# A change to a kernel

A Trainium2 kernel in raw Bass. Each change is traced through the code before it is run; then its result is given, and at the end why.

## The inputs

From the reference program:

~~~python
kernel_name = 'mk_seq_postln_d2_jaxref_r8_1966e7'
~~~

The reference program's inputs, by name, type and shape:

~~~text
L0_attn_x: float32 [16, 256, 128]
L0_attn_wq: float32 [128, 128]
L0_attn_wk: float32 [128, 128]
L0_attn_wv: float32 [128, 128]
L0_attn_wo: float32 [128, 128]
L0_ffn_Wfc_s: float32 [128, 512]
L0_ffn_bfc_s: float32 [512]
L0_ffn_Wproj_s: float32 [512, 128]
L0_ffn_bproj_s: float32 [128]
L0_ffn_Wr: float32 [128, 8]
L0_ffn_Wfc: float32 [8, 128, 512]
L0_ffn_bfc: float32 [8, 512]
L0_ffn_Wproj: float32 [8, 512, 128]
L0_ffn_bproj: float32 [8, 128]
L1_attn_Wq: float32 [128, 1024]
L1_attn_bq: float32 [1024]
L1_attn_Wk: float32 [128, 1024]
L1_attn_bk: float32 [1024]
L1_attn_Wv: float32 [128, 1024]
L1_attn_bv: float32 [1024]
L1_attn_Wo: float32 [1024, 128]
L1_attn_bo: float32 [128]
L1_ffn_ln_gamma: float32 [128]
L1_ffn_ln_beta: float32 [128]
L1_ffn_fc1_q: int32 [128, 512]
L1_ffn_fc1_scales: float32 [1, 512]
L1_ffn_fc1_bias: float32 [512]
L1_ffn_fc2_q: int32 [512, 128]
L1_ffn_fc2_scales: float32 [4, 128]
L1_ffn_fc2_bias: float32 [128]
~~~

## The kernel

This version passes the check below. Parts that the changes do not touch are left out, as marked.

~~~python
from contextlib import ExitStack
import numpy as np
import concourse.bass as bass
from concourse import mybir
F32 = mybir.dt.float32
BF16 = mybir.dt.bfloat16
F16 = mybir.dt.float16
U32 = mybir.dt.uint32
F32R = mybir.dt.float32r
I32 = mybir.dt.int32
ALU = mybir.AluOpType
ACT = mybir.ActivationFunctionType
# ... lines 13 to 15 left out
B, S = 16, 256
N = B * S
NT = N // P
TPB = S // P
# ... lines 20 to 25 left out
NE, HID = 8, 512
EXP = NE + 1
HC = HID // P
H1, DH1 = 16, 64
BLK = 512
# ... lines 31 to 34 left out
UNITS = 12
# ... lines 36 to 45 left out
FRONT = 6
# ... lines 47 to 50 left out
class Batch:
    def __init__(self, quad, rem, of=4, total=B):
        self.quad, self.rem, self.of, self.total = quad, rem, of, total
    def plus(self, k):
        r = self.rem + k
        return Batch(self.quad + r // self.of, r % self.of, self.of, self.total)
    def count(self, per, k=0):
        return self.quad * (self.of * per) + (self.rem * per + k)
    def fixed(self):
        return isinstance(self.quad, int)
    def index(self):
        return self.of * self.quad + self.rem if self.fixed() else None
    def valid(self):
        return not self.fixed() or 0 <= self.index() < self.total
# ... lines 65 to 75 left out
def over_sequences(eng, first, step, end=B + 1):
    for b in range(first, 2):
        step(Batch(b // 4, b % 4))
    loops = (B - 4) // 4
    with eng.Fori(0, loops) as i:
        for r in range(4):
            step(Batch(i, 2 + r).plus(0))
    for b in range(2 + 4 * loops, end):
        step(Batch(b // 4, b % 4))
AHEAD = 4
LATER = {0: 8, 10: 4, 11: 5, 12: 6, 13: 7}
def over_heads(eng, step):
    for b in range(-AHEAD, 2):
        step(Batch(b // 4, b % 4))
    loops = (B - AHEAD - 2) // 4
    with eng.Fori(0, loops) as i:
        for r in range(4):
            step(Batch(i, 2 + r).plus(0))
    for b in range(2 + 4 * loops, B):
        step(Batch(b // 4, b % 4))
# ... lines 96 to 102 left out
def over_pairs(eng, step):
# ... lines 104 to 106 left out
    with eng.Fori(0, loops) as i:
        for k in range(2, 4):
            step(Batch(i, 0, 2, NBLK).plus(k))
    for n in range(2 + 2 * loops, NBLK + 1):
        step(block4(n))
def block4(n):
    return Batch(n // 2, n % 2, 2, NBLK)
def expert(k):
    return (k + 1) % EXP
def build(nc, t):
    ctx = ExitStack()
    with ctx:
# ... lines 119 to 122 left out
        bank = [ctx.enter_context(nc.psum_tensor(f"bank{i}", [P, 512], F32)) for i in range(8)]
        X = sb("X", [P, NT, D])
# ... lines 125 to 224 left out
        beat = sb("beat", [P, UNITS + 1])
        xn = sb("xn", [P, TBK, D])
        with ExitStack() as stage1:
# ... lines 228 to 230 left out
            ET = sb1("ET", [P, UNITS, 512])
            w1 = sb1("w1", [P, EXP, HID])
        with ExitStack() as stage2:
# ... lines 234 to 244 left out
            spare = sb2("spare", [P, 8192 + UNITS * 512 - ARENA2 - 2 * BLK - EXP * HID - 4 * P - HID - ROUTED * TCOLS // 2])
# ... lines 246 to 249 left out
        ET3 = sb("ET3", [P, UNITS, 512])
# ... lines 251 to 257 left out
        probs, ge, wt, sel1, sel2, prb2 = (piece2(NT * NE).rearrange("p (n e) -> p n e", e=NE) for _ in range(6))
# ... lines 259 to 261 left out
        before = piece2(NE * (NT + 1)).rearrange("p (e n) -> p e n", e=NE)
# ... lines 263 to 273 left out
        hidS = pieceH(2 * HC * BLK).rearrange("p (r c t) -> p r c t", r=2, c=HC)
# ... lines 275 to 329 left out
        exp_done = sem("exp_done")
# ... lines 331 to 334 left out
        av_copied = sem("av_copied")
# ... lines 336 to 339 left out
        ln_step = sem("ln_step")
# ... lines 341 to 346 left out
        route_ready = sem("route_ready")
        gate_step = sem("gate_step")
        gate_exp = sem("gate_exp")
        sup_ready = sem("sup_ready")
        sgelu_done = sem("sgelu_done")
        sdown_ready = sem("sdown_ready")
        sacc_done = sem("sacc_done")
        chosen_ready = sem("chosen_ready")
        ranked = sem("ranked")
        slot_step = sem("slot_step")
        lanes_done = sem("lanes_done")
        ids_ready = sem("ids_ready")
        idx_ready = sem("idx_ready")
        tab_ready = sem("tab_ready")
        bias_in = sem("bias_in")
        bpart_step = sem("bpart_step")
        bscr_out = sem("bscr_out")
        brow_in = sem("brow_in")
        table_in = sem("table_in")
        shared_zeroed = sem("shared_zeroed")
        spread_in = sem("spread_in")
        t_xtr = sem("t_xtr")
        t_split = sem("t_split")
        t_up = sem("t_up")
        t_gelu = sem("t_gelu")
        t_tr = sem("t_tr")
        t_hT = sem("t_hT")
        t_down = sem("t_down")
        y_done = sem("y_done")
        c_idx = sem("c_idx")
        c_step = sem("c_step")
        c_rstd = sem("c_rstd")
        c_xn = sem("c_xn")
        c_kept = sem("c_kept")
        c_xT = sem("c_xT")
        c_copied = sem("c_copied")
        x1_out = [sem(f"x1_out{i}") for i in range(4)]
        xs_in = [sem(f"xs_in{i}") for i in range(4)]
        y_out = [sem(f"y_out{i}") for i in range(3)]
        yg_in = [sem(f"yg_in{i}") for i in range(2)]
        xt3_done = sem("xt3_done")
        w_coarse = sem("w_coarse")
        w1_split = sem("w1_split")
        w1_fined = sem("w1_fined")
        xp_done = sem("xp_done")
        w_fine = sem("w_fine")
        wv_fine = sem("wv_fine")
        ones_step = sem("ones_step")
        p3_ready = sem("p3_ready")
        relu_done = sem("relu_done")
        v3_done = sem("v3_done")
        s3_ready = sem("s3_ready")
        s3_taken = sem("s3_taken")
        num_ready = sem("num_ready")
        num_copied = sem("num_copied")
        att3_done = sem("att3_done")
        o3_ready = sem("o3_ready")
        ln3_step = sem("ln3_step")
        rstd3_step = sem("rstd3_step")
        xn3_done = sem("xn3_done")
        fq_in = sem("fq_in")
        deq_step = sem("deq_step")
        pre_step = sem("pre_step")
        prstd_step = sem("prstd_step")
        h_done = sem("h_done")
        bias_step = sem("bias_step")
        base_step = sem("base_step")
        hT_ready = sem("hT_ready")
        hT_copied = sem("hT_copied")
        hT_fine = sem("hT_fine")
        beta_step = sem("beta_step")
        up4_ready = sem("up4_ready")
        silu_done = sem("silu_done")
        down4_ready = sem("down4_ready")
# ... lines 421 to 426 stand in the diff
            def load_block(now):
                b = now.plus(AHEAD + 2)
                if now.fixed() and now.index() < 0:
                    wait(sp, vp_done, b.index() - 3)
                else:
                    sp.wait_ge(sc_ready, now.count(UNITS, UNITS))
                if not b.valid():
                    return
                at = b.count(S)
                src = t["xT"][:, at:at + S] if b.fixed() else t["xT"][:, bass.ds(at, S)]
                sp.dma_start(xb[:, b.rem, :], src).then_inc(xb_in[b.rem], 16)
            sp.dma_start(a0[:, :, :], t["a0"]).then_inc(a0_in, 16)
            load_block(Batch(-2, 2))
            sp.dma_start(rope[:, :, :], t["rope"]).then_inc(rope_in, 16)
            load_block(Batch(-2, 3))
            for dst, name in ((wr, "wr"), (rank, "rank")):
                sp.dma_start(dst[:, :], t[name]).then_inc(wr_in, 16)
            sp.dma_start(brem[:, 0, :], t["ball"]).then_inc(wr_in, 16)
            for dst, name in ((identb, "identb"), (maskb, "maskb"), (identf, "identf")):
                sp.dma_start(dst[:, :], t[name]).then_inc(w_in, 16)
            for lo in (0, 64):
                sp.dma_start(stack[lo + KST:lo + KST + NS, :, 1, :, :].rearrange("p r h t -> p r (h t)"),
                             t["ones"]).then_inc(w_in, 16)
            def step(b):
                nxt, n = b.plus(1), b.plus(AHEAD)
                if nxt.valid():
                    slot = nxt.rem % 2
                    sp.wait_ge(nmt_copied, nxt.count(1, 1))
                    sp.dma_start(maxscr[slot].rearrange("s h t -> (s h) t"),
                                 nmt[0:NS * H0, slot, :]).then_inc(max_out, 16)
                    sp.wait_ge(max_out, nxt.count(16, 16))
                    for q in range(2):
                        row = 64 * q + KST
                        sp.dma_start(stack[row:row + NS, nxt.rem, 0, :, :].rearrange("p (g h) t -> p g (h t)", g=2),
                                     maxscr[slot].rearrange("s (g q h) t -> q s g (h t)", g=2, q=2)[q]
                                     ).then_inc(max_in[nxt.rem], 16)
                if n.valid():
                    slot = n.rem % 2
                    sp.wait_ge(part_step, n.count(3, 3))
                    sp.dma_start(scr[slot].rearrange("i d h t -> (d h) i t"), parts[:, :, :]).then_inc(scr_out, 16)
                    load_block(b)
                    sp.wait_ge(scr_out, n.count(16, 16))
                    for q in range(2):
                        row = 64 * q
                        for m in (3, 2, 1):
                            src = bass.AP(scr.tensor, slot * 2 * NS * DK0 * ROW + q * ROW // 2,
                                          [[ROW, m * DK0], [(2 * NS - m) * DK0 * ROW, 2], [1, ROW // 2]])
                            sp.dma_start(stack[row:row + m * DK0, n.rem, :, :, :].rearrange("p k h t -> p k (h t)"),
                                         src).then_inc(stack_in[n.rem], 16)
                            row += m * DK0
            over_heads(sp, step)
            for dst, name in ((bq, "bq"), (bk, "bk"), (dtab, "dtab"), (fb1, "fb1"), (fs1, "fs1"), (gam, "gam"), (bet, "bet")):
                sp.dma_start(dst[:, :], t[name]).then_inc(w3_in, 16)
            sp.dma_start(wo[:, :, :], t["wo"].rearrange("(c p) n -> p c n", p=P)).then_inc(w3_in, 16)
            for dst, name in ((bv, "bv"), (bo, "bo"), (fb2, "fb2")):
                sp.dma_start(dst[:, :], t[name].partition_broadcast(P)).then_inc(w3_in, 16)
            sp.dma_start(sumb[:, :, :], t["sumb"]).then_inc(bias_in, 16)
            sp.dma_start(moec[:, :], t["moec"]).then_inc(bias_in, 16)
            sp.wait_ge(bpart_step, 5)
            sp.dma_start(bscr.rearrange("s (p n) -> p s n", p=P), bparts[:, :, :]).then_inc(bscr_out, 16)
            sp.wait_ge(bscr_out, 16)
            sp.dma_start(brow[0:NS, :], bscr).then_inc(brow_in, 16)
            sp.wait_ge(shared_zeroed, 1)
            sp.dma_start(shared_row[0:NS, :], bscr[:, NE * (HID + D):]).then_inc(brow_in, 16)
            sp.wait_ge(sc_ready, UNITS * B)
            sp.wait_ge(max_ready, UNITS * B)
            sp.wait_ge(av_ready, 4 * B)
            sp.dma_start(table, t["table"]).then_inc(table_in, 16)
            sp.dma_start(number, t["number"]).then_inc(table_in, 16)
# ... lines 496 to 528 left out
        def _(pe):
# ... lines 530 to 554 left out
            def max_pair(b, p):
                first = max_bank(b, p)
# ... lines 557 to 560 left out
                wait(pe, max_taken, b.count(UNITS, 2 * p - (2 if early(b) else 0)))
# ... lines 562 to 568 left out
                for n in range(len(heads)):
                    for side in range(2):
                        rows, hp = head_rows(pair[side][n], KST)
                        nc.tensor.matmul(bank[first + side][:, n * keys:(n + 1) * keys],
                                         stack[rows, b.rem, 0, hp, q0:q0 + P], stack[rows, b.rem, 1, hp, 0:keys],
                                         start=(n == 0), stop=False, skip_group_check=True)
                for side in range(2):
                    diag = bank[first + side][:, :].rearrange("p (h k) -> p h k", k=keys)[:, :, keys - P:keys]
                    nc.tensor.matmul(diag, identb[:, :], maskb[:, None, :].to_broadcast([P, len(heads), P]),
                                     start=False, stop=True, skip_group_check=True).then_inc(max_ready, 1)
            def score_pair(b, p):
                if p == 0:
                    pe.wait_ge(max_in[b.rem], (b.quad + 1) * 32)
                    if b.fixed() and b.index() == 0:
                        pe.wait_ge(max_taken, 2 * UNITS)
                wait(pe, exp_done, b.count(UNITS, 2 * p))
# ... lines 585 to 599 left out
            def weigh_values(b, g):
                pe.wait_ge(sel_done, b.count(UNITS, 6 * (g // 2) + 5 + g % 2))
                if g == 0:
                    pe.wait_ge(v_copied, b.count(1, 1))
                if g % 2 == 0:
                    wait(pe, av_copied, b.count(2, g // 2 - 1))
                out = bank[4 + g // 2][:, (g % 2) * S:(g % 2 + 1) * S]
                v = V0[:, b.rem]
                for r in range(HG):
                    h = HG * g + r
                    q = slice(VW * r, VW * (r + 1))
                    nc.tensor.matmul(out[q, :], v[:, 0, h, :], ET[:, 3 * g + r // 2, (r % 2) * S:(r % 2 + 1) * S],
                                     start=(g % 2 == 0), stop=False, skip_group_check=True)
                for r in range(HG):
                    h = HG * g + r
                    q = slice(VW * r, VW * (r + 1))
                    last = nc.tensor.matmul(out[q, P:S], v[:, 1, h, :], ET[:, 3 * g + 2, r * P:(r + 1) * P],
                                            start=False, stop=True, skip_group_check=True)
                last.then_inc(av_ready, 1)
            def transpose_values(b, a):
                pe.wait_ge(av_copied, b.count(2, a + 1))
                if a == 0:
                    pe.wait_ge(rope_read, b.plus(5).count(2, 2) if b.plus(5).valid() else 2 * B)
                else:
                    pe.wait_ge(v_copied, b.plus(4).count(1, 1) if b.plus(4).valid() else B)
                    if not b.plus(2).valid():
                        pe.wait_ge(ln_step, b.count(5, -4))
                for g in range(2):
                    for i in range(TPB):
                        at = (i * 2 + g) * P
                        last = nc.tensor.transpose(bank[7 - a][:, at:at + P],
                                                   av0[:, a, g * S + i * P:g * S + (i + 1) * P], identf[:, :])
                last.then_inc(avT_ready, 1)
            def transpose_max(b):
                pe.wait_ge(nm_step, b.count(4, 4))
                wait(pe, ln_step, b.count(5, -14))
# ... lines 636 to 642 left out
            def transpose_att(b):
                pe.wait_ge(att_done, b.count(2, 2))
                wait(pe, xT_copied, b.count(1, 0))
                for i in range(TPB):
                    last = nc.tensor.transpose(bank[7][:, i * P:(i + 1) * P], att0[:, i, :], identf[:, :])
                last.then_inc(attT_ready, 1)
            def out_project(b):
                pe.wait_ge(attT_copied, b.count(1, 1))
                for i in range(TPB):
                    last = nc.tensor.matmul(bank[6][:, i * D:(i + 1) * D], attT0[:, i * P:(i + 1) * P], a0[:, 5, :],
                                            start=True, stop=True)
                last.then_inc(wo_ready, 1)
            def transpose_norm(b):
                pe.wait_ge(xn_done, b.count(1, 1))
                if b.plus(1).valid():
                    pe.wait_ge(att_done, b.count(2, 3))
                else:
                    pe.wait_ge(attT_copied, B)
                for i in range(TPB):
                    last = nc.tensor.transpose(bank[7][:, i * P:(i + 1) * P], xn[:, i, :], identf[:, :])
                last.then_inc(xT_ready, 1)
            def route(first, end):
                if first == 0:
                    pe.wait_ge(wr_in, 48)
                    pe.wait_ge(max_taken, B * UNITS)
                pe.wait_ge(xT_copied, -(-end // TPB))
                for i in range(first, end):
                    last = nc.tensor.matmul(bank[2][:, i * NE:(i + 1) * NE], XT[:, i * P:(i + 1) * P], wr[:, :],
                                            start=True, stop=True)
                return last
            def keep_on(ps, count):
                unit = identb[:, None, :].to_broadcast([P, 4, P])
                for _ in range(count):
                    nc.tensor.matmul(ps[:, :].rearrange("p (r n) -> p r n", r=4), identb[:, :], unit, start=True, stop=True)
            def step(b):
                now, nxt, nxt2, prev, prev2 = b, b.plus(1), b.plus(2), b.plus(-1), b.plus(-2)
                values, n = b.plus(AHEAD - 1), b.plus(AHEAD)
                if b.fixed() and b.index() in (-2, -1):
                    pe.wait_ge(w_in, 80)
                    keep_on(bank[5], 36 if b.index() == -2 else 8)
                if b.fixed() and b.index() == B - 2:
                    pe.wait_ge(max_taken, B * UNITS)
                for p in range(UNITS // 2):
                    if b.fixed() and b.index() >= B - 2:
                        keep_on(bank[3], 2)
                    if now.valid():
                        score_pair(now, p)
                    if nxt2.valid():
                        max_pair(nxt2, p)
                    if p == 0:
                        if nxt.valid():
                            transpose_max(nxt)
                        if prev.valid():
                            weigh_values(prev, 2)
                            weigh_values(prev, 3)
                    if p == 1 and n.valid():
                        project(n)
                    if p == 2:
                        if values.valid():
                            project_values(values)
                        if prev.valid():
                            transpose_values(prev, 0)
                    if p == 3 and prev.valid():
                        transpose_values(prev, 1)
                    if p == 4:
                        if prev2.valid():
                            transpose_norm(prev2)
                        if now.valid():
                            weigh_values(now, 0)
                    if p == 5:
                        if prev.valid():
                            transpose_att(prev)
                        if now.valid():
                            weigh_values(now, 1)
                        if prev.valid():
                            out_project(prev)
                    if b.fixed() and b.index() == B - 1:
                        early = NT - 4 * TPB
# ... lines 721 to 741 stand in the diff
                pe.wait_ge(xp_done, 2 * n + 2)
                if n == 0:
                    pe.wait_ge(w1_fined, 1)
                if n == FRONT:
                    pe.wait_ge(t_gelu, TILES)
                    pe.wait_ge(t_hT, TILES)
                    pe.wait_ge(y_done, TILES)
# ... lines 749 to 765 stand in the diff
                    nc.tensor.matmul(out, ones_b[:, :], shared_row, start=True, stop=False,
                                     skip_group_check=True)
                    for c in range(HC):
                        last = nc.tensor.matmul(out, hidS[:, n % 2, c, i * P:(i + 1) * P], w2[:, NE, c, :],
                                                start=False, stop=(c == HC - 1), skip_group_check=True)
                last.then_inc(sdown_ready, 1)
            def rank_tokens():
                pe.wait_ge(bias_in, 32)
                pe.wait_ge(chosen_ready, 1)
                for k in range(2):
                    last = nc.tensor.matmul(bank[7][:, k * NT * NE:(k + 1) * NT * NE], sumb[:, k, :], chosen,
                                            start=True, stop=True)
                last.then_inc(ranked, 1)
            def list_tokens(q):
                pe.wait_ge(lanes_done, q + 1)
                for k in range(PER):
                    last = nc.tensor.matmul(bank[6][:, 0:TCOLS], at_lane[:, q, :, k], at_tile[:, q, :, k],
                                            start=(q + k == 0), stop=(q * PER + k == ROUTED - 1))
                last.then_inc(ids_ready, 1)
            def turn_rows(k):
                pe.wait_ge(xs_in[k % 4], 16 * (k // 4 + 1))
                wait(pe, t_split, 2 * (k - 1))
                nc.tensor.transpose(bank[4 + k % 2][:, 0:P], xs[:, k % 4, :], identf[:, :]).then_inc(t_xtr, 1)
            chosen_expert = {}
            def expert_up(k):
                chosen_expert[k] = e = pe.value_load(tab[0:1, k:k + 1], min_val=0, max_val=NE - 1)
                pe.wait_ge(t_split, 2 * k + 2)
                wait(pe, t_gelu, k - 1)
                out = bank[k % 2][:, :]
                nc.tensor.matmul(out, ones_b[:, :], brow[:, bass.ds(e * HID, HID)], start=True, stop=False)
                for n, (v, u) in enumerate(PRODUCTS):
                    last = nc.tensor.matmul(out, xsT[:, k % 2, u, :],
                                            w1p[v][:, bass.ds(e, 1), :].rearrange("p o n -> p (o n)"),
                                            start=False, stop=(n == 2))
                last.then_inc(t_up, 1)
            def turn_hidden(k):
                pe.wait_ge(t_gelu, k + 1)
                wait(pe, t_hT, k - 1)
                for c in range(HC):
                    last = nc.tensor.transpose(bank[2 + k % 2][:, c * P:(c + 1) * P],
                                               hidt[:, k % 2, c * P:(c + 1) * P], identf[:, :])
                last.then_inc(t_tr, 1)
            def expert_down(k):
                e = chosen_expert.pop(k)
                pe.wait_ge(t_hT, k + 1)
                wait(pe, y_done, k - 1)
                out = bank[6 + k % 2][:, 0:D]
                nc.tensor.matmul(out, ones_b[:, :], brow[:, bass.ds(e * D + NE * HID, D)], start=True, stop=False,
                                 skip_group_check=True)
                for c in range(HC):
                    last = nc.tensor.matmul(out, hidT[:, k % 2, c * P:(c + 1) * P],
                                            w2[:, bass.ds(e, 1), c, :].rearrange("p o d -> p (o d)"),
# ... lines 818 to 824 stand in the diff
                    shared_down(n)
                    if n == 0:
                        rank_tokens()
                    if n == LIST:
                        for q in range(CHUNKS):
                            list_tokens(q)
            shared(0, FRONT)
            pe.wait_ge(sacc_done, FRONT)
            pe.wait_ge(w1_fined, EXP)
            pe.wait_ge(tab_ready, 1)
            turn_rows(0)
            turn_rows(1)
            expert_up(0)
            for k in range(TILES):
                if k + 1 < TILES:
                    expert_up(k + 1)
                if k + 2 < TILES:
                    turn_rows(k + 2)
                turn_hidden(k)
                if k > 0:
                    expert_down(k - 1)
            expert_down(TILES - 1)
            shared(FRONT, NBLK)
            def transpose_sum(b):
                pe.wait_ge(c_xn, b.count(1, 1))
                if not b.fixed() or b.index() >= 2:
                    pe.wait_ge(num_copied, b.count(HG, -2 * HG + 2))
                for i in range(TPB):
                    last = nc.tensor.transpose(bank[4][:, i * P:(i + 1) * P], xn[:, i, :], identf[:, :])
                last.then_inc(c_xT, 1)
            def turn_beta():
                pe.wait_ge(sacc_done, NBLK)
                pe.wait_ge(w3_in, 14 * 16)
                pe.wait_ge(deq_step, 4)
                for c in range(HC):
                    last = nc.tensor.matmul(bank[7][:, c:c + 1], f1[:, c * P:(c + 1) * P].bitcast(F32), bet[:, :],
                                            start=True, stop=True)
                last.then_inc(beta_step, 1)
            pe.wait_ge(y_done, TILES)
            def project3(b, j):
                if j == 0:
                    pe.wait_ge(xt3_done, b.count(2, 2))
                if j < 10:
                    wait(pe, relu_done, b.count(16, 2 * (j - 1)) if j >= 2 else 0)
                if j < 2:
                    wait(pe, v3_done, b.count(4, -1 + j))
                if j >= 10:
                    pe.wait_ge(v3_done, b.count(4, j - 9))
                ps = bank[j % 2]
                x = xt3[:, b.rem % 2]
                if j < 8:
                    for k in range(2):
                        for n, (v, u) in enumerate(PRODUCTS):
                            last = nc.tensor.matmul(ps[:, k * S:(k + 1) * S], wqkv[v][:, k, j * P:(j + 1) * P],
                                                    x[:, u, :], start=(n == 0), stop=(n == 2))
                else:
                    if b.fixed() and b.index() == 0 and j == 8:
                        pe.wait_ge(wv_fine, 1)
                    i, half = divmod(j - 8, 2)
                    for n, (v, u) in enumerate(PRODUCTS):
                        last = nc.tensor.matmul(ps[:, :], x[:, u, i * P:(i + 1) * P],
                                                wqkv[v][:, 2, half * 512:(half + 1) * 512], start=(n == 0), stop=(n == 2))
                last.then_inc(p3_ready, 1)
            def scores3(b, i):
                half, _, u, pairs = unit3(2 * i)
                pe.wait_ge(relu_done, b.count(16, 2 * pairs[-1] + 2))
                wait(pe, s3_taken, b.count(UNITS, 2 * i))
                k0 = P if u == 2 else 0
                n_q = S - k0
# ... lines 894 to 900 left out
            def weigh3(b, g):
                pe.wait_ge(s3_taken, b.count(UNITS, 6 * (g // 2) + 6))
# ... lines 903 to 941 left out
            def cosformer(b, beside={}):
                nxt, prev = b.plus(1), b.plus(-1)
                for i in range(UNITS // 2):
# ... lines 945 to 965 left out
            cosformer(Batch(-1, 2))
# ... lines 967 to 969 left out
            cosformer(Batch(-1, 3))
# ... lines 971 to 1001 left out
            last_b = Batch(0, B - 1).plus(0)
# ... lines 1003 to 1027 left out
        def _(dve):
# ... lines 1029 to 1039 left out
            def pass_on():
                nc.vector.tensor_copy(beat[:, UNITS:UNITS + 1], mhalf[:, 0:1])
# ... lines 1042 to 1047 left out
            def take_max(b, i):
                g, u = paired(i)
                dve.wait_ge(max_ready, b.count(UNITS, i + 1))
# ... lines 1051 to 1058 left out
            def split_max(b):
                dve.wait_ge(max_taken, b.count(UNITS, UNITS))
# ... lines 1061 to 1079 left out
            def residual(b):
# ... lines 1081 to 1084 left out
                nc.vector.tensor_tensor(yres[:, 0:TPB, :], bank[6][:, 0:TPB * D].rearrange("p (t d) -> p t d", d=D),
                                        x, op=ALU.add).then_inc(ln_step, 1)
            def statistics(b):
                dve.wait_ge(ln_step, b.count(5, 1))
                for i in range(TPB):
                    nc.vector.bn_stats(bst[:, i, :], yres[:, i, :]).then_inc(ln_step, 1)
            def aggregate(b):
                dve.wait_ge(ln_step, b.count(5, 3))
                pass_on()
                for i in range(TPB):
                    nc.vector.bn_aggr(mv[:, i, :], bst[:, i, :]).then_inc(ln_step, 1)
# ... lines 1096 to 1103 left out
            def step(b):
                nxt2, prev, prev2, n = b.plus(2), b.plus(-1), b.plus(-2), b.plus(AHEAD)
                for p in range(UNITS // 2):
# ... lines 1107 to 1124 left out
            def gated(ins):
                steps[0] += 1
                ins.then_inc(gate_step, 1)
                dve.wait_ge(gate_step, steps[0])
# ... lines 1129 to 1132 left out
            dve.wait_ge(sc_ready, UNITS * B)
            dve.wait_ge(max_ready, UNITS * B)
            last_b = Batch(0, B - 1).plus(0)
            apply_norm(Batch(0, B - 2).plus(0))
# ... lines 1137 to 1142 left out
            dve.wait_ge(route_ready, 1)
            gated(nc.vector.tensor_reduce(gmax, logits, axis=AX.X, op=ALU.max))
            gated(nc.vector.tensor_tensor(probs, logits, every(gmax), op=ALU.subtract))
            dve.wait_ge(gate_exp, 1)
            gated(nc.vector.tensor_reduce(gsum, prb2, axis=AX.X, op=ALU.add))
            gated(nc.vector.reciprocal(grec, gsum))
            gated(nc.vector.tensor_tensor(probs, prb2, every(grec), op=ALU.mult))
            for p, top, wm, sel in ((probs, top1, wmax, sel1), (prb2, top2, wmax2, sel2)):
# ... lines 1151 to 1155 left out
                if sel is sel1:
                    gated(nc.vector.scalar_tensor_tensor(prb2, sel1, -4.0, probs, op0=ALU.mult, op1=ALU.add))
# ... lines 1158 to 1163 left out
            def shared_sum(n):
# ... lines 1165 to 1168 left out
                nc.vector.tensor_tensor(x, bank[(4 if n < FRONT else 6) + n % 2][:, :]
# ... lines 1170 to 1229 left out
            for n in range(LIST + 1, FRONT):
# ... lines 1231 to 1291 left out
            def add_bias3(b, u):
                dve.wait_ge(p3_ready, b.count(UNITS, u + 9))
# ... lines 1294 to 1299 left out
            def weight3(b, j):
                dve.wait_ge(s3_ready, b.count(UNITS, j + 1))
# ... lines 1302 to 1377 left out
            def cosformer(b):
                nxt, prev, prev2 = b.plus(1), b.plus(-1), b.plus(-2)
                for j in range(UNITS):
# ... lines 1381 to 1405 left out
            cosformer(Batch(-1, 2))
            for n in range(FRONT, NBLK):
# ... lines 1408 to 1435 left out
            last_b = Batch(0, B - 1).plus(0)
# ... lines 1437 to 1483 left out
        def _(act):
# ... lines 1485 to 1491 left out
            def load_expert(e):
                if isinstance(e, int):
                    n = expert(e) - 1
                    first, second = (t["w1s"], t["w2s"]) if n < 0 else (t["w1"][n], t["w2"][n])
                    act.dma_start(w1[:, e, :], first).then_inc(w1_in, 16)
# ... lines 1497 to 1513 left out
            def exponentials(b, i):
                g, u = paired(i)
                act.wait_ge(sc_ready, b.count(UNITS, i + 1))
                if u == 0:
                    wait(act, av_ready, b.count(4, g - 3))
                nc.scalar.activation(ET[:, 3 * g + u, :], bank[i % 2][:, :], ACT.Exp, scale=DK0 ** -0.5).then_inc(exp_done, 1)
            def copy_values(b):
                act.wait_ge(vp_done, b.count(1, 1))
                wait(act, av_ready, b.count(4, -12))
                nc.scalar.activation(V0[:, b.rem, :, :, 0:DK0],
                                     bank[6][:, 0:TPB * D].rearrange("p (t h d) -> p t h d", t=TPB, d=DK0),
                                     ACT.Copy).then_inc(v_copied, 1)
            def first_part(b):
                act.wait_ge(rope_step, b.count(1, 1))
                wait(act, scr_out, b.count(16, 0))
                nc.scalar.activation(part(0), qk[:, :, :], ACT.Copy).then_inc(part1, 1)
            def copy_av(b, a):
                act.wait_ge(av_ready, b.count(4, 2 * a + 2))
                wait(act, avT_ready, b.count(2, a - 1))
                nc.scalar.activation(av0[:, a], bank[4 + a][:, :], ACT.Copy).then_inc(av_copied, 1)
            def second_part(b):
                act.wait_ge(part_step, b.count(3, 1))
                nc.scalar.activation(part(1), rem1[:, :, :], ACT.Copy).then_inc(part_step, 1)
            def copy_att(b):
                act.wait_ge(attT_ready, b.count(1, 1))
                wait(act, wo_ready, b.count(1, 0))
                nc.scalar.activation(attT0[:, :], bank[7][:, 0:S], ACT.Copy).then_inc(attT_copied, 1)
            def copy_tokens(b):
                act.wait_ge(xT_ready, b.count(1, 1))
                at = b.count(S)
                x = XT[:, at:at + S] if b.fixed() else XT[:, bass.ds(at, S)]
                nc.scalar.activation(x, bank[7][:, 0:S], ACT.Copy).then_inc(xT_copied, 1)
            def copy_max(b):
                act.wait_ge(nmt_ready, b.count(1, 1))
                wait(act, max_out, b.count(16, -16))
                nc.scalar.activation(nmt[:, b.rem % 2, :], bank[6][:, 0:S // 2].bitcast(BF16), ACT.Copy).then_inc(nmt_copied, 1)
            def step(b):
                nxt, prev, prev2 = b.plus(1), b.plus(-1), b.plus(-2)
                values, n = b.plus(AHEAD - 1), b.plus(AHEAD)
                for i in range(UNITS):
                    if b.valid():
                        exponentials(b, i)
                    if i == 1 and nxt.valid():
                        copy_max(nxt)
                    if i == 2 and prev.valid():
                        copy_av(prev, 1)
                    if i == 5 and values.valid():
                        copy_values(values)
                    if i == 6 and n.valid():
                        first_part(n)
                    if i == 8 and n.valid():
                        second_part(n)
                    if i == 9 and prev2.valid():
                        copy_tokens(prev2)
                if prev.valid():
                    copy_att(prev)
                if b.valid():
                    copy_av(b, 0)
                load_later(b)
            act.wait_ge(consts, 1)
            over_heads(act, step)
            def coarse(experts):
                for k in experts:
                    nc.scalar.activation(w1_coarse[:, k, :], w1[:, k, :], ACT.Copy).then_inc(w1_split, 1)
            last_b = Batch(0, B - 1).plus(0)
            copy_av(last_b, 1)
            copy_tokens(Batch(0, B - 2).plus(0))
            act.wait_ge(max_ready, UNITS * B)
            act.wait_ge(w1_in, (1 + 2 * EXP) * 16)
# ... lines 1583 to 1599 stand in the diff
                wait(act, y_out[k % 3], 16 * (k // 3))
                nc.scalar.activation(ys[:, k % 3, :], bank[6 + k % 2][:, 0:D], ACT.Copy).then_inc(y_done, 1)
            for k in range(TILES):
                act.wait_ge(t_up, k + 1)
                wait(act, t_tr, k - 1)
                nc.scalar.activation(hidt[:, k % 2, :], bank[k % 2][:, :], ACT.Gelu_apprx_tanh).then_inc(t_gelu, 1)
                if k > 0:
                    copy_result(k - 1)
            copy_result(TILES - 1)
            for n in range(FRONT, NBLK):
                shared_gelu(n)
            act.wait_ge(w3_in, 14 * 16)
            for k, w in enumerate((wq, wk, wv)):
                nc.scalar.activation(wqkv[0][:, k, :], w[:, :], ACT.Copy).then_inc(w_coarse, 1)
            def copy_sum(b):
                act.wait_ge(c_xT, b.count(1, 1))
                at = b.count(S)
                x = XT[:, at:at + S] if b.fixed() else XT[:, bass.ds(at, S)]
                nc.scalar.activation(x, bank[4][:, 0:S], ACT.Copy).then_inc(c_copied, 1)
            def cosformer(b, beside={}):
                nxt, prev = b.plus(1), b.plus(-1)
                def copy_num(b, g):
                    act.wait_ge(num_ready, b.count(8, 2 * g + 2))
                    wait(act, att3_done, b.count(HG, g - 3))
                    nc.scalar.activation(num[:, 2 * g:2 * g + 2, :].rearrange("p c t -> p (c t)"), bank[4][:, :], ACT.Copy).then_inc(num_copied, 1)
                for j in range(UNITS):
                    if j in beside:
                        beside[j]()
                    if j < 8 and nxt.valid():
                        act.wait_ge(p3_ready, nxt.count(UNITS, j + 1))
                        if j == 0:
                            wait(act, s3_ready, nxt.count(UNITS, -UNITS))
                        for k, bias in enumerate((bq, bk)):
                            nc.scalar.activation(QK[:, nxt.rem % 2, k, j, :], bank[j % 2][:, k * S:(k + 1) * S],
                                                 ACT.Relu, bias=bias[:, j:j + 1]).then_inc(relu_done, 1)
                    if j in (0, 2) and prev.valid():
                        copy_num(prev, 2 + j // 2)
                    if j in (7, 9) and b.valid():
                        copy_num(b, (j - 7) // 2)
                if b.plus(2).valid():
                    copy_sum(b.plus(2))
            cosformer(Batch(-1, 2))
            cosformer(Batch(-1, 3))
            act.wait_ge(spread_in, 16)
            nc.scalar.activation(spread_r[:, :, :], spread, ACT.Copy).then_inc(w_coarse, 1)
            over_sequences(act, 0, cosformer, end=B)
            def activations(n):
                for c in range(HC):
                    act.wait_ge(up4_ready, n * HC + c + 1)
                    if c == 0:
                        wait(act, down4_ready, n - 1)
                    nc.scalar.activation(yT[:, n % 2, c, :], bank[c][:, :], ACT.Silu,
                                         bias=beta1[:, 1, c:c + 1], scale=fs1[:, c:c + 1]).then_inc(silu_done, 1)
            def copy_tokens4(n):
                act.wait_ge(hT_ready, n + 1)
                wait(act, up4_ready, n * HC - HC)
                nc.scalar.activation(hT[0][:, n % 2, :], bank[7][:, :], ACT.Identity,
                                     bias=none[:, :], scale=gam[:, :]).then_inc(hT_copied, 1)
            def apply_last(n):
                act.wait_ge(rstd4_step, 4 * n + 4)
                act.wait_ge(hT_ready, n + 1)
                for i in range(TBK):
                    last = nc.scalar.activation(normed[:, n * TBK + i, :], yo[:, n % 2, i, :], ACT.Identity,
                                                bias=offsetz[:, i:i + 1], scale=rstdz[:, i:i + 1])
                last.then_inc(xo_done, 1)
            def apply_half(n, half):
                act.wait_ge(rstd4_step, 4 * n + 4 * half + 4)
                act.wait_ge(hT_ready, n + 1)
                for i in (2 * half, 2 * half + 1):
# ... lines 1669 to 1676 left out
            last_b = Batch(0, B - 1).plus(0)
# ... lines 1678 to 1680 left out
            act.wait_ge(s3_ready, UNITS * B)
# ... lines 1682 to 1696 left out
        def _(pool):
# ... lines 1698 to 1707 left out
            def select(b, i):
                g, u = paired(i)
                pool.wait_ge(exp_done, b.count(UNITS, i + 1))
# ... lines 1711 to 1716 left out
            def deviation(b):
                pool.wait_ge(ln_step, b.count(5, 5))
# ... lines 1719 to 1736 left out
            def step(b):
# ... lines 1738 to 1740 left out
                for i in range(UNITS):
# ... lines 1742 to 1756 left out
            for at in range(-AHEAD, B):
                step(Batch(at // 4, at % 4))
            def split_block(n):
                halves = xp_tail if n == FRONT + 1 else xp
                wait(pool, sup_ready, min(n, FRONT) * HC)
                x = XT[:, n * BLK:(n + 1) * BLK]
                nc.gpsimd.tensor_copy(halves[:, 0, :], x).then_inc(xp_done, 1)
                pool.wait_ge(xp_done, 2 * n + 1)
                nc.gpsimd.tensor_tensor(halves[:, 1, :], x, halves[:, 0, :].bitcast(F32), op=ALU.subtract).then_inc(xp_done, 1)
# ... lines 1766 to 1771 left out
            deviation(Batch(0, B - 2).plus(0))
            keep(Batch(0, B - 2).plus(0))
            pool.wait_ge(sc_ready, UNITS * B)
            pool.wait_ge(max_ready, UNITS * B)
# ... lines 1776 to 1780 left out
            last_b = Batch(0, B - 1).plus(0)
# ... lines 1782 to 1787 left out
            for n in range(3, FRONT):
# ... lines 1789 to 1802 left out
            for k in range(TILES):
# ... lines 1804 to 1807 left out
                if k in (20, 30):
                    split_block(FRONT + (k == 30))
# ... lines 1810 to 1843 left out
            def cosformer(b):
# ... lines 1845 to 1849 left out
                if nxt2.valid():
                    finish_sum(nxt2)
                    wait(pool, p3_ready, nxt2.count(UNITS, -UNITS))
# ... lines 1853 to 1864 left out
            cosformer(Batch(-1, 2))
            cosformer(Batch(-1, 3))
# ... lines 1867 to 1894 left out
            last_b = Batch(0, B - 1).plus(0)
# ... lines 1896 to 1977 left out
~~~

## The check

Each version is built for the chip and then run in the instruction-level simulator with its race detector on. The run must end, and the outputs must be finite and agree with the reference within bounds. A version can fail by a data race, a semaphore race, a deadlock, NaN or inf, wrong values, a read of memory that it has not written, or a refusal by the build. The simulator fills memory that was never written with NaN and refuses most reads of bytes that still belong to an earlier tile.

## Change 1, to the kernel above

~~~diff
--- before.py
+++ after.py
@@ -421,6 +421,8 @@
         z_step = sem("z_step")
         rstd4_step = sem("rstd4_step")
         xo_done = sem("xo_done")
+        def shared_chunk(n, c):
+            return bank[4] if (n, c) == (0, 2) else bank[c]
         block = ctx.enter_context(nc.Block())
         @block.sync
         def _(sp):
@@ -721,21 +723,6 @@
                         route(early * p // 6, early * (p + 1) // 6)
             pe.wait_ge(a0_in, 16)
             over_heads(pe, step)
-            last_b = Batch(0, B - 1).plus(0)
-            weigh_values(last_b, 2)
-            weigh_values(last_b, 3)
-            transpose_values(last_b, 0)
-            transpose_norm(Batch(0, B - 2).plus(0))
-            transpose_values(last_b, 1)
-            route(NT - 4 * TPB, NT - 2 * TPB)
-            transpose_att(last_b)
-            out_project(last_b)
-            route(NT - 2 * TPB, NT - TPB)
-            transpose_norm(last_b)
-            route(NT - TPB, NT).then_inc(route_ready, 1)
-            pe.wait_ge(exp_done, B * UNITS)
-            pe.wait_ge(av_copied, 2 * B)
-            pe.wait_ge(ln_step, 5 * B)
             def shared_bank(n):
                 return bank[(4 if n < FRONT else 6) + n % 2]
             def shared_up(n):
@@ -749,17 +736,34 @@
                 halves = xp_tail if n == FRONT + 1 else xp
                 for c in range(HC):
                     wait(pe, sgelu_done, n * HC + c - 3)
-                    if (n, c) == (0, 2):
-                        pe.wait_ge(gate_step, 2)
                     for k, (v, u) in enumerate(PRODUCTS):
                         w = ws_fine[:, c * P:(c + 1) * P] if v else w1_coarse[:, NE, c * P:(c + 1) * P]
-                        last = nc.tensor.matmul(bank[c][:, :], w, halves[:, u, :],
+                        last = nc.tensor.matmul(shared_chunk(n, c)[:, :], w, halves[:, u, :],
                                                 start=(k == 0), stop=(k == 2))
                     last.then_inc(sup_ready, 1)
+            last_b = Batch(0, B - 1).plus(0)
+            weigh_values(last_b, 2)
+            weigh_values(last_b, 3)
+            transpose_values(last_b, 0)
+            transpose_norm(Batch(0, B - 2).plus(0))
+            transpose_values(last_b, 1)
+            route(NT - 4 * TPB, NT - 2 * TPB)
+            transpose_att(last_b)
+            out_project(last_b)
+            route(NT - 2 * TPB, NT - TPB)
+            pe.wait_ge(exp_done, B * UNITS)
+            pe.wait_ge(av_copied, 2 * B)
+            shared_up(0)
+            transpose_norm(last_b)
+            route(NT - TPB, NT).then_inc(route_ready, 1)
+            pe.wait_ge(exp_done, B * UNITS)
+            pe.wait_ge(av_copied, 2 * B)
+            pe.wait_ge(ln_step, 5 * B)
             def shared_down(n):
                 pe.wait_ge(sgelu_done, n * HC + HC)
                 wait(pe, sacc_done, n - 1)
                 if n == 0:
+                    pe.wait_ge(gate_step, 2)
                     pe.wait_ge(brow_in, 32)
                 for i in range(TBK):
                     out = shared_bank(n)[:, i * D:(i + 1) * D]
@@ -818,7 +822,8 @@
                                             start=False, stop=(c == HC - 1), skip_group_check=True)
                 last.then_inc(t_down, 1)
             def shared(first, end):
-                shared_up(first)
+                if first > 0:
+                    shared_up(first)
                 for n in range(first, end):
                     if n + 1 < end:
                         shared_up(n + 1)
@@ -1583,17 +1588,18 @@
             coarse([NE, 0, 1])
             copy_att(last_b)
             coarse(range(2, NE))
-            copy_tokens(last_b)
-            act.wait_ge(gate_step, 2)
-            nc.scalar.activation(prb2, probs, ACT.Exp).then_inc(gate_exp, 1)
             def shared_gelu(n):
                 for c in range(HC):
                     act.wait_ge(sup_ready, n * HC + c + 1)
                     if c == 0:
                         wait(act, sdown_ready, n - 1)
-                    nc.scalar.activation(hidS[:, n % 2, c, :], bank[c][:, :], ACT.Gelu_apprx_tanh,
+                    nc.scalar.activation(hidS[:, n % 2, c, :], shared_chunk(n, c)[:, :], ACT.Gelu_apprx_tanh,
                                          bias=b1[:, 0, c:c + 1]).then_inc(sgelu_done, 1)
-            for n in range(FRONT):
+            shared_gelu(0)
+            copy_tokens(last_b)
+            act.wait_ge(gate_step, 2)
+            nc.scalar.activation(prb2, probs, ACT.Exp).then_inc(gate_exp, 1)
+            for n in range(1, FRONT):
                 shared_gelu(n)
             def copy_result(k):
                 act.wait_ge(t_down, k + 1)
~~~

### Trace

**Step 1. The hunks in order.**
- Hunk 1 adds `shared_chunk(n, c)`: bank 4 for (0, 2), otherwise `bank[c]`.
- Hunk 2 removes the PE tail (`weigh_values(last_b, 2)` through `pe.wait_ge(ln_step, 5 * B)`) from before `shared_up`'s definition. It touches banks 2, 4 to 7, `route_ready`, `exp_done`, `av_copied` and `ln_step`.
- Hunk 3 removes the (0, 2) wait `gate_step >= 2` and sends the matmul to `shared_chunk`. The tail returns with `exp_done`, `av_copied` and `shared_up(0)` ahead of `transpose_norm(last_b)`. `gate_step >= 2` goes into `shared_down(0)`.
- Hunk 4 makes `shared(first, end)` call `shared_up(first)` only when `first > 0`.
- Hunk 5 has ACT run `shared_gelu(0)` before `copy_tokens(last_b)` and the gate's Exp. The later loop starts at n = 1.

**Step 2. Are all blocks issued once and in order?**
`shared_up(0)` is now explicit. `shared(0, 6)` skips `shared_up(0)` and issues `shared_up(1)`, `shared_down(0)`, `shared_up(2)` and so on up to `shared_down(5)`. `shared(6, NBLK)` still starts with `shared_up(6)`. On ACT, n = 0 is followed by 1 to 5 and then 6 on. `sup_ready` and `sgelu_done` each count four per block in block order. The counts match.

**Step 3. Banks of `shared_up(0)`: 0, 1, 4, 3.**
- Banks 0 and 1 were read by `exponentials`. `pe.wait_ge(exp_done, B * UNITS)` stands directly before the call, with B * UNITS = 192, so this closes.
- Bank 4 held groups 0 and 1 of the attention values. `copy_av(b, 0)` reads it, and `pe.wait_ge(av_copied, 2 * B)` (32) covers that read.
- Bank 3 was used by the maxima and by `keep_on(bank[3], 2)`. The maxima are read by DVE's `take_max`, and PE waited `max_taken >= B * UNITS` in `step(B - 2)`. `keep_on` is PE's own work, and the Trainium skill states that matmuls start and complete in program order, so writes land in order.
- Bank 2, holding the route logits, is avoided for block 0.

**Step 4. Does bank 4 survive its second use?**
Chunk (0, 2) is read by `shared_gelu(0)` at c = 2, which waits `sup_ready >= 3`. The next writer is `shared_down(0)`, because `shared_bank(0)` is bank 4. It begins with `pe.wait_ge(sgelu_done, n * HC + HC)`, which is 4, so all four reads are finished. Writer and reader use the same helper, so no chunk is read from the wrong bank.

**Step 5. The waits that no longer precede `shared_up(0)`.**
`ln_step >= 5 * B` protected bank 6, read by `residual`. Block 0's up uses no bank 6. The first shared use of bank 6 is at n >= FRONT, long after the retained wait. `route_ready` is an increment on the last route matmul and still follows `transpose_norm(last_b)`.

**Step 6. Can the new order deadlock?**
PE's `shared_up(0)` waits `xp_done >= 2` and `w1_fined >= 1`. In-block waits are `sgelu_done >= c - 3`, at most 0 at c = 3, so they need nothing from ACT. ACT's `shared_gelu(0)` needs `sup_ready` 1 to 4, and PE supplies these before it needs `xT_copied` 32 for the final route. ACT had already issued `copy_att(last_b)`, needed by `out_project(last_b)`, so no PE–ACT cycle appears. The producer of `w1_fined` and the place of Pool's `split_block(0)` are in omitted lines. A hang through them cannot be confirmed or excluded.

**Step 7. New early write to `hidS`.**
`shared_gelu(0)` writes `hidS[:, 0, c, :]` earlier, before DVE's gate. `hidS` comes from `pieceH`, and what shares those bytes is omitted, so the overlap stays undecided. `b1` is covered only as far as the printed `act.wait_ge(w1_in, (1 + 2 * EXP) * 16)` shows. The activation's PSUM source and SBUF destination are legal for ScalarE.

**Step 8. Who protects the logits in bank 2 now?**
`route` writes `bank[2][:, i * NE:(i + 1) * NE]` and the last call increments `route_ready`. DVE then waits `route_ready >= 1` and performs `tensor_reduce(gmax, logits, ...)`, giving `gate_step` 1, then `tensor_tensor(probs, logits, every(gmax), ...)`, giving `gate_step` 2. The view `logits` is defined in an omitted line, but the readout after `route_ready` and the old wait `if (n, c) == (0, 2): pe.wait_ge(gate_step, 2)` before the `bank[c]` write with c = 2 place it in bank 2.

The next writer of bank 2 is now `shared_up(1)` at c = 2, since `shared_chunk(1, 2)` is `bank[2]`. The PE order after the route is:
- `route(...).then_inc(route_ready, 1)`;
- waits on `exp_done`, `av_copied` and `ln_step`, none of which involves the gate;
- `shared(0, FRONT)` with n = 0, which calls `shared_up(1)` first;
- `shared_down(0)`, which holds the relocated `pe.wait_ge(gate_step, 2)`.

The relocated wait is therefore behind the write it would have to guard.

**Step 9. Is the order supplied indirectly?**
At (1, 2) PE waits `sgelu_done >= 4 + 2 - 3 = 3`. In the old ACT order every gelu followed `act.wait_ge(gate_step, 2)`, so a value of 3 implied the gate reads. Now increments 1 to 4 come from `shared_gelu(0)`, ahead of `copy_tokens(last_b)` and that wait. All four can be present before `route_ready` exists.

The other wait is `xp_done >= 4`, from Pool's `split_block(1)`. Its printed wait is `sup_ready >= 4`, which `shared_up(0)` meets before the last route. `xp_done` carries no gate condition in the printed lines. Pool's lines around the call are omitted, so a gate wait there is not visible. `w1_fined` is waited on only for n = 0.

With real numbers: `route_ready` = 1, `sgelu_done` = 4, `xp_done` = 4 and `gate_step` = 0 is a reachable state. PE may then run chunks 0 and 1 and start chunk 2 with `start=True` while DVE still reads the 256 logits. The Trainium skill's PSUM page says engines are unsynchronised per bank × quadrant, and that a TensorE write against a VectorE read there raises a collision even on different columns. This is a write-after-read with no ordering edge.

**Step 10. Later blocks.**
`shared_up(2)` follows `shared_down(0)` and so does have `gate_step >= 2` before it. Its bank 2 write also waits `sgelu_done >= 7`, which covers the gelu read of chunk (1, 2). Only block 1 is exposed.

**Step 11. Weighing.**
The missing order between DVE's two logit reads and PE's (1, 2) matmul follows from the printed waits. Only an omitted Pool wait before `split_block(1)` could supply it. The undecided `hidS` overlap and the Pool position in step 6 rank below it. The race detector should report bank 2, PE write against DVE read, before values are compared.

Verdict before the run: it fails with a data race (chance of passing: 12 in 100).

### Result

The version failed with a data race.

~~~text
PsumBankConflict: PSUM bank conflict (core 0): PE WRITE(bank2) and the earlier DVE READ(bank2) both use PSUM bank 2, partitions 0-31, and nothing orders them: the earlier instruction is DVE instruction #496 and engine PE is only synchronized with DVE instructions through #495.
Prior Instruction I-11725 : DVE TensorReduce wait:S[route_ready]>=1 out=[dt.float32@arena2_set+1536:[[4224, 128], [1, 32]]] in=[dt.float32@bank2_set:[[512, 128], [8, 32], [1, 8]]] op=AluOpType.max axis=AxisListType.X  update:S[gate_step]++1
Current Instruction I-2899 :  PE Matmult wait:S[sgelu_done]>=3 out=[dt.float32@bank2_set:[[512, 128], [1, 512]]] in=[dt.float32r@xp_set:[[1024, 128], [1, 512]], dt.float32r@w1_coarse_set+4352:[[4608, 128], [1, 128]]] start_tensor_calc=True stop_tensor_calc=False tile_size=(128, 128) tile_position=(0, 0) 
~~~

## Trying a fix

Steps 8 and 9 already found this fault. DVE #496, the `TensorReduce` that follows `route_ready`, reads bank2 while the PE `Matmult` of chunk (1, 2) waits only for `sgelu_done` 3. The `gate_step` wait must move from `shared_down(0)` to that chunk.

~~~diff
--- before.py
+++ after.py
@@ -737,4 +737,6 @@
                 for c in range(HC):
                     wait(pe, sgelu_done, n * HC + c - 3)
+                    if (n, c) == (1, 2):
+                        pe.wait_ge(gate_step, 2)
                     for k, (v, u) in enumerate(PRODUCTS):
                         w = ws_fine[:, c * P:(c + 1) * P] if v else w1_coarse[:, NE, c * P:(c + 1) * P]
@@ -764,5 +766,4 @@
                 wait(pe, sacc_done, n - 1)
                 if n == 0:
-                    pe.wait_ge(gate_step, 2)
                     pe.wait_ge(brow_in, 32)
                 for i in range(TBK):
~~~

`gate_step` 2 follows both DVE reads of the logits, so chunk (1, 2) can no longer meet them. PE has issued `route_ready` by then, and the printed DVE steps up to count 2 need nothing later from PE, so no cycle arises. `shared_down(0)` comes after `shared_up(1)` on PE and inherits the wait. The early `hidS` write and Pool's left-out lines remain the risk, since the first message may hide a second conflict; passing is still likely. Chance of passing: 86 in 100.

The patched version passed the check.

The run confirms that the patched version passes the check; it was not run on a chip. The patch cures the fault: chunk (1, 2) now follows both DVE reads of the logits. Chunks 0 and 1 of block 1 stay free to run beside the gate's first two steps; chunk 3 is held with chunk 2, because it comes after it on PE. A wait before `shared_up(1)` would also serve, but would hold those chunks.

## Why change 1 failed

The deciding rule is that two engines may not use one PSUM bank and quadrant when nothing orders them. The Trainium skill's PSUM page says a TensorE write meeting a VectorE read there raises `PSUM_COLLISION` and can return wrong data. Before the change, chunk (0, 2) waited for the gate directly, and that covered block 1. A run on the chip can go wrong when timing brings the two together, or if the write lands first (not run).

The trace in hindsight. The forecast before the run was right. Step 9 decided it, together with step 8, which had already shown the relocated wait standing behind the write.

False: step 1's "banks 2, 4 to 7": the removed calls use 2, 5, 6 and 7, since groups 2 and 3 go to `bank[4 + g // 2]` = 5. False: step 6's "`xT_copied` 32": `-(-end // TPB)` with end = NT gives B = 16. Step 9's "`w1_fined` is waited on only for n = 0" holds inside `shared_up` alone; PE also waits for `EXP` later.

Steps 6, 7 and 9 left Pool's place and the `hidS` bytes open. The message rules out a Pool wait that orders the pair; the patched version, with `shared_gelu(0)` equally early, meets no hang or overlap in the check.

To carry over. When one block's PSUM chunk is moved to another bank so that it can run early, check the next block's write to the old bank, and whether the waits that used to imply the old reader had finished still imply it once the other engine's work is moved early too.
